# A change to a kernel

A Trainium2 kernel in raw Bass. Each change is traced through the code before it is run; then its result is given, and at the end why.

## The inputs

From the reference program:

~~~python
kernel_name = 'mk_cond_resid_d4_seqx_r2_4bebe5'
~~~

The reference program's inputs, by name, type and shape:

~~~text
x: float32 [32, 128, 2048]
cond_128: float32 [32, 128]
fside_S_0: float32 [128]
L0_cond_W0: float32 [128, 128]
L0_cond_b0: float32 [128]
L0_cond_W1: float32 [128, 128]
L0_cond_b1: float32 [128]
L0_cond_W2: float32 [128, 8]
L0_cond_b2: float32 [8]
L0_cond_weight: float32 [8, 128, 128, 1]
L0_cond_bias_k: float32 [8, 128]
L1_cond_weight: float32 [128, 32, 9]
L1_cond_c_weight: float32 [128, 128]
L2_cond_W0: float32 [128, 128]
L2_cond_b0: float32 [128]
L2_cond_W1: float32 [128, 128]
L2_cond_b1: float32 [128]
L2_cond_W2: float32 [128, 8]
L2_cond_b2: float32 [8]
L2_cond_weight: float32 [8, 128, 128, 1]
L2_cond_bias_k: float32 [8, 128]
L3_cond_W0: float32 [128, 128]
L3_cond_b0: float32 [128]
L3_cond_W1: float32 [128, 128]
L3_cond_b1: float32 [128]
L3_cond_W2: float32 [128, 8]
L3_cond_b2: float32 [8]
L3_cond_weight: float32 [8, 128, 128, 1]
L3_cond_bias_k: float32 [8, 128]
~~~

## The kernel

This version passes the check below. Parts that the changes do not touch are left out, as marked.

~~~python
import itertools
from contextlib import ExitStack
import concourse.bass as bass
from concourse import mybir
F32 = mybir.dt.float32
F32R = mybir.dt.float32r
ALU = mybir.AluOpType
ACT = mybir.ActivationFunctionType
AX_X = mybir.AxisListType.X
P = 128
B = 32
L = 2048
K = 8
PH = 4
G = 4
CG = P // G
T = L // PH
TAPS = 9
SHIFTS = 3
TAPMATS = SHIFTS * PH
# ... lines 21 to 31 stand in the diff
HALVES = 2
PER = PH // HALVES
YBUFS = 4
CONV_A = 18
LAG = 2
LAST_WAIT = 5
N_COND, N_B0, N_B1, N_W0 = 0, B, B + NL, B + 2 * NL
N_W1 = N_W0 + NL * P
N_W2 = N_W1 + NL * P
N_B2 = N_W2 + NL * K
# ... lines 42 to 49 stand in the diff
    if value > 0:
        eng.wait_ge(semaphore, value)
def cond_resid_kernel(nc, x, net, consts, mix, bias, conv, c_weight, w3, out):
    with ExitStack() as ctx:
        def sb(name, shape, dt=F32):
            return ctx.enter_context(nc.sbuf_tensor(name, shape, dt))
        def sem(name):
            return ctx.enter_context(nc.semaphore(name))
        def two(name, shape, dt=F32):
            return [sb(f"{name}{j}", shape, dt) for j in range(2)]
        x_sb = two("x_sb", [P, G, T])
        x_hi = two("x_hi", [P, PER, T], F32R)
        x_lo = two("x_lo", [P, PER, T], F32R)
        x1_hi = two("x1_hi", [P, PH, T + 2], F32R)
        x1_lo = two("x1_lo", [P, PH, T + 2], F32R)
        x2_hi = two("x2_hi", [P, G, T], F32R)
        x2_lo = two("x2_lo", [P, G, T], F32R)
        y_all = sb("y_all", [P, YBUFS, PER, T])
        a0_hi = two("a0_hi", [P, G, P], F32R)
        a0_lo = two("a0_lo", [P, G, P], F32R)
        m_hi = two("m_hi", [P, G, P], F32R)
        m_lo = two("m_lo", [P, G, P], F32R)
        a0_rep = sb("a0_rep", [P, 2, G, PAIR, P])
        m_rep = sb("m_rep", [P, 2, G, PAIR, P])
        a0_all = sb("a0_all", [P, B, P])
        m_all = sb("m_all", [P, B, P])
        conv_hi = sb("conv_hi", [P, TAPMATS, P], F32R)
        conv_lo = sb("conv_lo", [P, TAPMATS, P], F32R)
# ... lines 78 to 87 stand in the diff
        conv_f = sb("conv_f", [P, TAPMATS, P])
        cw_sb = sb("cw_sb", [P, P])
        d_sb = sb("d_sb", [P, B])
        bias_sb = sb("bias_sb", [K, NL, P])
        att3_diag = sb("att3_diag", [K, K, B])
        ones_k = sb("ones_k", [K, P])
        idle_sb = sb("idle_sb", [P, 2 * P], F32R)
        hid0 = sb("hid0", [P, NL, B])
        hid1 = sb("hid1", [P, NL, B])
        lmax = sb("lmax", [NB, 1])
        lsub = sb("lsub", [NB, K])
# ... lines 99 to 124 stand in the diff
        w1_sb = net_sb[:, N_W1:N_W1 + NL * P].rearrange("p (n m) -> p n m", n=NL)
        w2_sb = net_sb[:, N_W2:N_W2 + NL * K].rearrange("p (n k) -> p n k", n=NL)
        b2_sb, ones_sb = net_sb[0:NL, N_B2:N_B2 + K], net_sb[0:NL, N_ONES:N_ONES + NB]
        b0_sb, b1_sb = net_sb[:, N_B0:N_B0 + NL], net_sb[:, N_B1:N_B1 + NL]
        def banks(name, n):
            return ctx.enter_context(nc.psum_tensor(name, [P, n, T], F32))
# ... lines 131 to 137 stand in the diff
        bias_loaded = sem("bias_loaded")
        c_weight_loaded = sem("c_weight_loaded")
        d_ready = sem("d_ready")
        d_saved = sem("d_saved")
        d_loaded = sem("d_loaded")
        conv_loaded = sem("conv_loaded")
        e_loaded = sem("e_loaded")
        x_loaded = [sem(f"x_loaded{j}") for j in range(2)]
        x_first = [sem(f"x_first{j}") for j in range(2)]
# ... lines 147 to 151 left out
        chain = sem("chain")
        pool_chain = sem("pool_chain")
        h_made = [sem(f"h{n}_made") for n in range(2)]
        gelus = [sem(f"gelus{n}") for n in range(2)]
        logits_made = sem("logits_made")
        logits_less_max = sem("logits_less_max")
# ... lines 158 to 172 stand in the diff
        mix_out_a = sem("mix_out_a")
        c_made = sem("c_made")
        bias_out = sem("bias_out")
        c2_att_ready = sem("c2_att_ready")
        e_made = sem("e_made")
        e_out = sem("e_out")
        m_made = sem("m_made")
        m_out = sem("m_out")
# ... lines 181 to 184 left out
        x_hi_done = sem("x_hi_done")
        x_lo_done = sem("x_lo_done")
        l0_done = sem("l0_done")
        x1_hi_done = sem("x1_hi_done")
        x1_lo_done = sem("x1_lo_done")
        conv_done = sem("conv_done")
        x2_hi_done = sem("x2_hi_done")
        x2_lo_done = sem("x2_lo_done")
        y_done = sem("y_done")
        y_out = sem("y_out")
# ... lines 195 to 218 stand in the diff
            def load_half(n, h):
                sp.dma_start(x_sb[n % 2][:, PER * h:PER * (h + 1)],
                             x[n, :, PER * h:PER * (h + 1), :]).then_inc(x_first[h], DMA)
            def load(n):
                wait(sp, x_lo_done, HALVES * (n - 1))
                sp.dma_start(x_sb[n % 2][:], x[n]).then_inc(x_loaded[n % 2], DMA)
            def save(src, scratch, first, last, saved):
                sp.dma_start(scratch[first:last].rearrange("q p x -> p q x"),
                             src[:, PAIR * first:PAIR * last, :].rearrange("p (q n) m -> p q (n m)",
                                                                           n=PAIR)).then_inc(saved, DMA)
            def replicate(scratch, dst, loaded, pair, phases):
                for p in phases:
                    sp.dma_start(dst[rows(p), pair % 2].rearrange("c g n m -> c g (n m)"),
                                 scratch[pair].rearrange("(g c) x -> c g x", g=G)).then_inc(loaded[pair % 2], DMA)
            def replicate_a0(pair, phases):
                if pair < B // PAIR:
                    sp.wait_ge(a0_saved[min(pair, 1)], DMA)
                    wait(sp, a0_split, 2 * PAIR * (pair - 1))
                    replicate(a0_dram, a0_rep, a0_rep_loaded, pair, phases)
            def replicate_m(pair, phases):
                if pair < B // PAIR:
                    sp.wait_ge(m_saved[min(PAIR * pair // QUAD, 1)], DMA)
                    wait(sp, m_split, 2 * PAIR * (pair - 1))
                    replicate(m_dram, m_rep, m_rep_loaded, pair, phases)
            def store_last(p):
                k = HALVES * (B - 1) + p // PER
                if p % 2 == 0:
                    sp.wait_ge(y_out, PH * (B - 1) + p // 2 + 1)
                else:
                    sp.wait_ge(last_out, p // 2 + 1)
                sp.dma_start(out[B - 1, :, p, :], y_all[:, k % YBUFS, p % PER]).then_inc(stored[k % YBUFS], DMA)
            def store(n, h):
# ... lines 251 to 258 stand in the diff
            sp.dma_start(cw_sb[:], c_weight).then_inc(c_weight_loaded, DMA)
            for n in range(1, NL):
                sp.dma_start(mix_f[n], mix[:, n]).then_inc(mix_loaded[n], DMA)
# ... lines 262 to 281 stand in the diff
            sp.wait_ge(e_made, 1)
            sp.wait_ge(bias_out, 1)
            replicate_m(0, range(PH))
            load(3)
            sp.wait_ge(m_out, B // QUAD)
            save(m_all, m_dram, QUAD // PAIR, B // PAIR, m_saved[1])
            for n in range(B):
                part = range(PER * (n % 2), PER * (n % 2 + 1))
# ... lines 290 to 295 left out
                    store(n - 1, 1)
            for p in range(PH):
                store_last(p)
            for j in range(YBUFS):
                parts = HALVES * B // YBUFS + (j in [(HALVES * (B - 1) + h) % YBUFS for h in range(HALVES)])
                sp.wait_ge(stored[j], DMA * parts)
# ... lines 302 to 308 stand in the diff
                pe.matmul(h_ps[layer][n], w, a, start=True, stop=True).then_inc(h_made[layer], 1)
            def logits():
                pe.matmul(logits_ps[0:NB], ones_sb, b2_sb, start=True, stop=False, skip_group_check=True)
                for n in range(NL):
                    pe.wait_ge(gelus[1], n + 1)
                    mm = pe.matmul(logits_ps[rows(n)], hid1[:, n, :], w2_sb[:, n, :], start=False, stop=True,
                                   skip_group_check=True)
                mm.then_inc(logits_made, 1)
# ... lines 317 to 323 stand in the diff
                          stop=True).then_inc(att_t_made, 1)
            def fill(n):
                for _ in range(n):
                    pe.matmul(prep_ps[1][:, 0:2 * P], idle_sb[:, 0:P], idle_sb[:], start=True, stop=True)
# ... lines 328 to 357 stand in the diff
                pe.wait_ge(bias_loaded, DMA)
                pe.wait_ge(ones_set, 1)
                pe.wait_ge(att3_diag_ready, 1)
                pe.wait_ge(d_ready, 1)
                pe.matmul(c0_ps, bias_sb[:, 0, :], att_t[:, 0, :], start=True, stop=True)
                pe.matmul(att3_ps.rearrange("p k n -> p (k n)"), ones_k[:], att3_diag[:].rearrange("j k n -> j (k n)"),
                          start=True, stop=True)
                pe.matmul(c2_ps, bias_sb[:, 1, :], att_t[:, 1, :], start=True, stop=True).then_inc(c_made, 1)
            def bias_e(options):
                if 0 in options:
                    pe.wait_ge(e_loaded, DMA)
                    pe.wait_ge(c2_att_ready, 1)
                    for n in range(1, NL):
                        pe.matmul(e_ps, bias_sb[:, n, :], att_t[:, n, :], start=(n == 1), stop=False)
                for k in options:
                    mm = pe.matmul(e_ps, w3_sb[:, k, :], c2_att[:, k, :], start=False, stop=(k == K - 1))
# ... lines 374 to 383 stand in the diff
                for g in range(G):
# ... lines 385 to 392 stand in the diff
                            mm.then_inc(l0_done, 1)
                        yield
            def conv_steps(n, g):
                if n == 0 and g == 0:
# ... lines 397 to 403 stand in the diff
                for j in range(TAPMATS):
                    s, q = j // PH, j % PH
                    for w, a in ((conv_hi, x1_hi), (conv_lo, x1_hi), (conv_hi, x1_lo)):
                        mm = pe.matmul(cv_ps[:, g, :], w[rows(g), j, :], a[n % 2][rows(g), q, s:s + T],
                                       start=(i == 0), stop=(i == steps - 1))
                        i += 1
                        if i == steps:
                            mm.then_inc(conv_done, 1)
                        yield
            def out_bank(n, p):
                return (cv_ps if n == B - 1 else aux_ps)[:, p, :]
            def out_steps(n, p):
                pe.wait_ge(m_split, 2 * (n + 1))
                pe.wait_ge(x2_lo_done, PH * (n + 1))
                if n + 2 < B:
                    pe.wait_ge(x1_lo_done, PH * (n + 2) + p + 1)
                elif n + 2 == B:
                    pe.wait_ge(y_out, PH * (n - 1) + p + 1)
                i, steps = 0, 3 * G
                for g in range(G):
                    for w, a in ((m_hi, x2_hi), (m_lo, x2_hi), (m_hi, x2_lo)):
                        mm = pe.matmul(out_bank(n, p), w[n % 2][rows(p), g, :], a[n % 2][rows(p), g, :],
                                       start=(i == 0), stop=(i == steps - 1))
                        i += 1
                        if i == steps:
                            mm.then_inc(y_done, 1)
# ... lines 430 to 441 left out
                yield from conv_steps(B - 1, g)
                yield from out_steps(B - 2, g)
                for _ in range(LAST_WAIT - LAG * g):
                    yield
                yield from out_steps(B - 1, g)
            def in_turn(quads):
# ... lines 448 to 473 stand in the diff
            def gelu(layer, n):
# ... lines 475 to 498 stand in the diff
                    nc.scalar.activation(x1_hi[n % 2][:, p, 1:T + 1], aux_ps[:, p, :], ACT.Identity,
                                         bias=c0_all[:, n:n + 1]).then_inc(x1_hi_done, 1)
            def x2_out(n):
                if n == 0:
                    act.wait_ge(d_loaded, PH * DMA)
                for g in range(G):
                    act.wait_ge(conv_done, PH * n + g + 1)
                    nc.scalar.activation(x2_hi[n % 2][:, g, :], cv_ps[:, g, :], ACT.Identity,
                                         bias=d_all[:, g, n:n + 1]).then_inc(x2_hi_done, 1)
            def evacuate_y(n, phases=range(PH)):
                for p in phases:
                    k = HALVES * n + p // PER
                    if p % PER == 0:
                        wait(act, stored[k % YBUFS], DMA * (k // YBUFS))
                    act.wait_ge(y_done, PH * n + p + 1)
                    bank = cv_ps if n == B - 1 else aux_ps
                    nc.scalar.activation(y_all[:, k % YBUFS, p % PER, :], bank[:, p, :], ACT.Identity,
                                         bias=e_all[:, n:n + 1]).then_inc(y_out, 1)
# ... lines 517 to 538 stand in the diff
                    x2_out(n - 1)
                if n + 1 < B:
                    x1_out(n + 1)
                if n == 1:
                    act.wait_ge(e_out, 1)
                if 0 < n < B - 2:
# ... lines 545 to 548 left out
            evacuate_y(B - 1, range(0, PH, 2))
        @block.gpsimd
        def _(pool):
            nc.gpsimd.memset(ones_k[:], 1.0).then_inc(ones_set, 1)
            for j in range(2):
                for buf in (x1_hi[j], x1_lo[j]):
# ... lines 555 to 568 stand in the diff
                pool.wait_ge(a0_rep_loaded[pair % 2], DMA * PH * (pair // 2 + 1))
                wait(pool, l0_done, PH * (n - 1))
                nc.gpsimd.tensor_copy(a0_hi[n % 2][:], src).then_inc(a0_split, 1)
                pool.wait_ge(a0_split, 2 * n + 1)
                nc.gpsimd.tensor_tensor(a0_lo[n % 2][:], src, a0_hi[n % 2][:].bitcast(F32),
                                        ALU.subtract).then_inc(a0_split, 1)
            def split_m(n):
                pair = n // PAIR
                src = m_rep[:, pair % 2, :, n % PAIR, :]
                pool.wait_ge(m_rep_loaded[pair % 2], DMA * PH * (pair // 2 + 1))
                wait(pool, y_done, PH * (n - 1))
                nc.gpsimd.tensor_copy(m_hi[n % 2][:], src).then_inc(m_split, 1)
                pool.wait_ge(m_split, 2 * n + 1)
# ... lines 582 to 604 stand in the diff
                split_m(n)
        @block.vector
        def _(dve):
            steps = [0]
            def after(ins):
# ... lines 610 to 627 stand in the diff
                split_x_lo(n, h)
            def x1_out(n):
                for p in range(PH):
                    dve.wait_ge(x1_hi_done, PH * n + p + 1)
                    nc.vector.scalar_tensor_tensor(x1_lo[n % 2][:, p, 1:T + 1], aux_ps[:, p, :], c0_all[:, n:n + 1],
                                                   x1_hi[n % 2][:, p, 1:T + 1].bitcast(F32), ALU.add,
                                                   ALU.subtract).then_inc(x1_lo_done, 1)
            def x2_out(n):
                if n == 0:
                    dve.wait_ge(d_loaded, PH * DMA)
                for g in range(G):
                    dve.wait_ge(x2_hi_done, PH * n + g + 1)
# ... lines 640 to 703 stand in the diff
                k = HALVES * (B - 1) + p // PER
                dve.wait_ge(stored[k % YBUFS], DMA * (k // YBUFS))
                dve.wait_ge(y_done, PH * (B - 1) + p + 1)
                nc.vector.tensor_scalar(y_all[:, k % YBUFS, p % PER, :], cv_ps[:, p, :], e_all[:, B - 1:B], None,
                                        ALU.add).then_inc(last_out, 1)
_INS = ["x", "net", "consts", "mix", "bias", "conv", "c_weight", "w3"]
def kernel(**inputs):
    import numpy as np
    import concourse.bacc as bacc
    from concourse.bass_utils import run_bass_kernel_spmd
    a = {n: np.asarray(v) for n, v in inputs.items()}
    layers = ("L0", "L2", "L3")
    def stack(name, axis):
        return np.stack([a[f"{n}_cond_{name}"] for n in layers], axis=axis)
    taps = a["L1_cond_weight"].reshape(G, CG, CG, TAPS)
    conv = np.zeros((G, CG, SHIFTS, PH, PH, CG), np.float32)
    for s in range(SHIFTS):
        for q in range(PH):
            for p in range(PH):
                k = PH * (s - 1) + q - p + TAPS // 2
# ... lines 724 to 730 stand in the diff
        "net": np.concatenate([a["cond_128"].T, stack("b0", 1), stack("b1", 1), stack("W0", 1).reshape(P, NL * P),
                               stack("W1", 1).reshape(P, NL * P), stack("W2", 1).reshape(P, NL * K),
# ... lines 733 to 740 stand in the diff
        "bias": stack("bias_k", 1).reshape(K, NL * P),
        "w3": w[2].transpose(2, 0, 1).reshape(P, K * P),
        "conv": conv.reshape(P, TAPMATS, P),
        "c_weight": a["L1_cond_c_weight"].T,
    }
    nc = bacc.Bacc("TRN2", target_bir_lowering=False, num_devices=1)
    arrays, args = {}, []
    for name in _INS:
        v = np.ascontiguousarray(laid[name])
        arrays[f"in_{name}_dram"] = v
        args.append(nc.dram_tensor(f"in_{name}_dram", v.shape, mybir.dt.from_np(v.dtype), kind="ExternalInput").ap())
    args.append(nc.dram_tensor("out_dram", (B, P, PH, T), F32, kind="ExternalOutput").ap())
    cond_resid_kernel(nc, *args)
    got = run_bass_kernel_spmd(nc, [arrays], core_ids=[0]).results[0]["out_dram"]
    return np.ascontiguousarray(got.transpose(0, 1, 3, 2)).reshape(B, P, L)
~~~

## The check

Each version is built for the chip and then run in the instruction-level simulator with its race detector on. The run must end, and the outputs must be finite and agree with the reference within bounds. A version can fail by a data race, a semaphore race, a deadlock, NaN or inf, wrong values, a read of memory that it has not written, or a refusal by the build. The simulator fills memory that was never written with NaN and refuses most reads of bytes that still belong to an earlier tile.

## Change 1, to the kernel above

~~~diff
--- before.py
+++ after.py
@@ -21,11 +21,11 @@
 NL = 3
 OG = 16
 NOG = P // OG
-HO = OG // 2
-HALF_ROWS = P // 2
-ROUND = 2
-ROUNDS = NOG // ROUND
-MIXES = NL * ROUNDS
+HO = OG // G
+LANES = 4
+MIXES = NL * NOG
+BY_SCALAR = [t % 2 == 0 or t == 9 for t in range(MIXES)]
+DIAGONAL = OG * (LANES - 1) + HO
 DMA = 16
 PAIR = 2
 QUAD = 4
@@ -42,8 +42,6 @@
 N_ONES = N_B2 + K
 NB = NL * B
 NET_COLS = N_ONES + NB
-def half_rows(h):
-    return slice(HALF_ROWS * h, HALF_ROWS * (h + 1))
 def rows(g):
     return slice(CG * g, CG * (g + 1))
 def wait(eng, semaphore, value):
@@ -78,10 +76,11 @@
         c0_all = sb("c0_all", [P, B])
         d_all = sb("d_all", [P, G, B])
         e_all = sb("e_all", [P, B])
-        consts_sb = sb("consts_sb", [P, P + OG + HO + 1 + CG])
-        eye_sb, diagonal_sb = consts_sb[:, 0:P], consts_sb[:, P:P + OG]
-        mask_sb = consts_sb[:, P + OG:P + OG + HO]
-        fside_sb, eye32_sb = consts_sb[:, P + OG + HO:P + OG + HO + 1], consts_sb[:, P + OG + HO + 1:]
+        consts_sb = sb("consts_sb", [P, P + DIAGONAL + HO + 1 + CG])
+        eye_sb, diagonal_sb = consts_sb[:, 0:P], consts_sb[:, P:P + DIAGONAL]
+        mask_sb = consts_sb[:, P + DIAGONAL:P + DIAGONAL + HO]
+        fside_sb = consts_sb[:, P + DIAGONAL + HO:P + DIAGONAL + HO + 1]
+        eye32_sb = consts_sb[:, P + DIAGONAL + HO + 1:]
         a0_dram = nc.dram_tensor("a0_pairs", [B // PAIR, P, PAIR * P], F32).ap()
         d_dram = nc.dram_tensor("d_rows", [P, B], F32).ap()
         m_dram = nc.dram_tensor("m_pairs", [B // PAIR, P, PAIR * P], F32).ap()
@@ -99,26 +98,26 @@
         lexp = sb("lexp", [NB, K])
         lsum = sb("lsum", [NB, 1])
         linv = sb("linv", [NB, 1])
-        shares = sb("shares", [NB, 2, K, HO])
-        att_hi = sb("att_hi", [P, NL, B], F32R)
+        shares = sb("shares", [NB, LANES, K, HO])
+        spread = sb("spread", [P, NL, B, HO])
         att_t = sb("att_t", [K, NL, B])
         c2_sb = sb("c2_sb", [P, B])
         c2_att = sb("c2_att", [P, K, B])
-        def by_og(flat, at):
-            return flat[:, at:at + NOG * P].rearrange("p (g m) -> p g m", g=NOG)
         m_flat = m_all[:].rearrange("p n m -> p (n m)")
-        mix_f = [by_og(m_flat, NOG * P * n) for n in range(NL)]
-        mix_diagonal = [m_flat[:, NOG * P * n:NOG * P * n + NOG * (P + OG)].rearrange(
-            "p (g m) -> p g m", g=NOG)[:, :, 0:OG] for n in range(NL)]
+        mix_f, mix_diagonal = [], []
+        for flat in (m_flat[:, 0:2 * NOG * P], m_flat[:, 2 * NOG * P:], a0_rep[:].rearrange("p s g k m -> p (s g k m)")):
+            at = flat.shape[1] - NOG * P
+            mix_f.append(flat[:, at:].rearrange("p (g m) -> p g m", g=NOG))
+            mix_diagonal.append([flat[:, first - skip:first - skip + G * (P + HO)].rearrange(
+                "p (j m) -> p j m", j=G)[:, :, skip:skip + DIAGONAL]
+                for first, skip in ((at, 0), (at + G * P + LANES * OG, P + HO - DIAGONAL))])
         rep_flat = m_rep[:].rearrange("p s g k m -> p (s g k m)")
         net_sb = rep_flat[:, 0:NET_COLS]
         w3_sb = rep_flat[:, K * P:2 * K * P].rearrange("p (k m) -> p k m", k=K)
-        x2_flat = [[b[:].rearrange("p g t -> p (g t)") for b in pair] for pair in (x2_hi, x2_lo)]
-        mix_parts = [[by_og(x2_flat[half][n // 2], NOG * P * (n % 2)) for half in range(2)] for n in range(NL)]
-        def by_batch(flat, at):
-            return flat[:, at:at + B * HO].rearrange("p (b o) -> p b o", b=B)
-        spread = [[by_batch(b[:].rearrange("p j m -> p (j m)"), 0) for b in (conv_hi, conv_lo)]]
-        spread += [[by_batch(x2_flat[half][1], NOG * P + B * HO * n) for half in range(2)] for n in range(NL - 1)]
+        def x_parts(n, h):
+            if n == 1:
+                return x2_hi[1][:, PER * h:PER * (h + 1)], x2_lo[1][:, PER * h:PER * (h + 1)]
+            return x_hi[h][:], x_lo[h][:]
         a23_all = [y_all[:].rearrange("p s q t -> p (s q t)").rearrange("p (n m) -> p n m", n=B), m_all]
         cond_sb = net_sb[:, N_COND:N_COND + B]
         w0_sb = net_sb[:, N_W0:N_W0 + NL * P].rearrange("p (n m) -> p n m", n=NL)
@@ -131,7 +130,6 @@
         cv_ps = banks("cv_ps", G)
         aux_ps = banks("aux_ps", G)
         net_loaded = sem("net_loaded")
-        net1_loaded = sem("net1_loaded")
         net2_loaded = sem("net2_loaded")
         consts_loaded = sem("consts_loaded")
         mix_loaded = [sem(f"mix_loaded{n}") for n in range(NL)]
@@ -158,15 +156,12 @@
         exp_done = sem("exp_done")
         shares_ready = sem("shares_ready")
         att_made = sem("att_made")
-        att_split = sem("att_split")
         ones_set = sem("ones_set")
         idle_set = sem("idle_set")
         att3_diag_ready = sem("att3_diag_ready")
         att_t_made = sem("att_t_made")
         att_t_ready = sem("att_t_ready")
-        spread_hi = [sem(f"spread_hi{n}") for n in range(NL)]
-        spread_lo = [sem(f"spread_lo{n}") for n in range(NL)]
-        mix_split = [sem(f"mix_split{n}") for n in range(NL)]
+        spread_ready = sem("spread_ready")
         mix_made = sem("mix_made")
         mix_eyed = [sem(f"mix_eyed{n}") for n in range(NL)]
         mix_out_v = sem("mix_out_v")
@@ -195,24 +190,22 @@
         last_out = sem("last_out")
         prep_ps = [cv_ps[:, 2, :], cv_ps[:, 3, :], cv_ps[:, 0, :], cv_ps[:, 1, :]]
         RING = len(prep_ps)
-        MIX_RING = 3
-        def mix_bank(n, half):
-            return (*prep_ps, aux_ps[:, 2, :], aux_ps[:, 3, :])[2 * (n % MIX_RING) + half]
-        def mix_columns(n, half):
-            layer, j = n // ROUNDS, ROUND * OG * (n % ROUNDS)
+        mix_ps = [*prep_ps, aux_ps[:, 2, :], aux_ps[:, 3, :], aux_ps[:, 0, :]]
+        MIX_RING = len(mix_ps)
+        def mix_bank(t):
+            return mix_ps[t % MIX_RING].rearrange("p (j b o) -> p b j o", j=G, b=B)
+        def mix_columns(t):
+            layer, u = t // NOG, t % NOG
             to = a0_all if layer == 0 else a23_all[layer - 1]
-            return to[:, :, j:j + ROUND * OG].rearrange("p b (g h o) -> p h g b o", g=ROUND, h=2)[:, half]
+            return to[:, :, OG * u:OG * (u + 1)].rearrange("p b (j o) -> p b j o", j=G)
+        def mix_taken(t):
+            return mix_out_a if BY_SCALAR[t] else mix_out_v, sum(by == BY_SCALAR[t] for by in BY_SCALAR[:t + 1])
         h_ps = [[cv_ps[:, h, 0:B]] + [aux_ps[:, 2 * h + n, 0:B] for n in range(NL - 1)] for h in range(2)]
         logits_ps = cv_ps[:, 2, 0:K]
-        d_ps = aux_ps[:, 1, 128:128 + B]
-        c2_ps = aux_ps[:, 1, 256 + B:256 + 2 * B]
-        att3_ps = aux_ps[:, 0, 256:256 + K * B].rearrange("p (k n) -> p k n", k=K)
-        c0_ps = aux_ps[:, 1, 256:256 + B]
         att_ps = aux_ps[:, 0, 0:NB].rearrange("p (n b) -> p n b", b=B)
-        att_lo_ps = aux_ps[:, 0, 128:128 + NB].rearrange("p (n b) -> p n b", b=B)
         att_t_ps = aux_ps[0:K, 1, 0:NB].rearrange("k (n b) -> k n b", b=B)
-        QUAD_RING = RING - 1
-        e_ps = prep_ps[QUAD_RING][:, 0:B]
+        c0_ps, d_ps, c2_ps, e_ps = (aux_ps[:, 1, P + B * i:P + B * (i + 1)] for i in range(4))
+        att3_ps = aux_ps[:, 1, 2 * P:2 * P + K * B].rearrange("p (k n) -> p k n", k=K)
         block = ctx.enter_context(nc.Block())
         @block.sync
         def _(sp):
@@ -251,8 +244,7 @@
                 k = HALVES * n + h
                 sp.wait_ge(y_out, PH * n + PER * (h + 1))
                 sp.dma_start(out[n, :, PER * h:PER * (h + 1), :], y_all[:, k % YBUFS]).then_inc(stored[k % YBUFS], DMA)
-            sp.dma_start(net_sb[:, :N_W0 + P], net[:, :N_W0 + P]).then_inc(net_loaded, DMA)
-            sp.dma_start(net_sb[:, N_W0 + P:N_W1], net[:, N_W0 + P:N_W1]).then_inc(net1_loaded, DMA)
+            sp.dma_start(net_sb[:, :N_W1], net[:, :N_W1]).then_inc(net_loaded, DMA)
             sp.dma_start(net_sb[:, N_W1:], net[:, N_W1:]).then_inc(net2_loaded, DMA)
             sp.dma_start(mix_f[0], mix[:, 0]).then_inc(mix_loaded[0], DMA)
             sp.dma_start(consts_sb[:], consts).then_inc(consts_loaded, DMA)
@@ -262,20 +254,21 @@
             sp.dma_start(bias_sb[:], bias.rearrange("k (n m) -> k n m", n=NL)).then_inc(bias_loaded, DMA)
             load_half(0, 0)
             load_half(0, 1)
+            sp.dma_start(w3_sb, w3.rearrange("p (k m) -> p k m", k=K)).then_inc(e_loaded, DMA)
             sp.dma_start(conv_f[:], conv).then_inc(conv_loaded, DMA)
-            sp.dma_start(w3_sb, w3.rearrange("p (k m) -> p k m", k=K)).then_inc(e_loaded, DMA)
-            sp.wait_ge(mix_out_v, ROUNDS)
-            sp.wait_ge(mix_out_a, ROUNDS)
+            sp.wait_ge(d_ready, 1)
+            sp.dma_start(d_dram, d_sb[:]).then_inc(d_saved, DMA)
+            sp.wait_ge(*mix_taken(NOG - 2))
+            sp.wait_ge(*mix_taken(NOG - 1))
             save(a0_all, a0_dram, 0, 1, a0_saved[0])
             replicate_a0(0, range(PH))
             load(1)
-            sp.wait_ge(d_ready, 1)
-            sp.dma_start(d_dram, d_sb[:]).then_inc(d_saved, DMA)
             save(a0_all, a0_dram, 1, B // PAIR, a0_saved[1])
             load(2)
             sp.wait_ge(d_saved, DMA)
             for p in range(PH):
                 sp.dma_start(d_all[rows(p)], d_dram.rearrange("(g c) b -> c g b", g=G)).then_inc(d_loaded, DMA)
+            sp.wait_ge(mix_made, MIXES)
             replicate_a0(1, range(PH))
             sp.wait_ge(m_out, 1)
             save(m_all, m_dram, 0, QUAD // PAIR, m_saved[0])
@@ -302,7 +295,7 @@
         @block.tensor
         def _(pe):
             def hidden(layer, n):
-                pe.wait_ge(net2_loaded if layer else net1_loaded if n else net_loaded, DMA)
+                pe.wait_ge(net2_loaded if layer else net_loaded, DMA)
                 if layer:
                     pe.wait_ge(gelus[0], n + 1)
                 w, a = (w1_sb[:, n, :], hid0[:, n, :]) if layer else (w0_sb[:, n, :], cond_sb)
@@ -317,7 +310,7 @@
             def attention():
                 pe.wait_ge(consts_loaded, DMA)
                 pe.wait_ge(shares_ready, 1)
-                pe.matmul(att_ps.rearrange("p n b -> p (n b)"), shares[:].rearrange("q h k o -> q (h k o)"),
+                pe.matmul(att_ps.rearrange("p n b -> p (n b)"), shares[:].rearrange("q c k o -> q (c k o)"),
                           eye_sb[0:NB, 0:NB], start=True, stop=True).then_inc(att_made, 1)
                 bias_d()
                 pe.matmul(att_t_ps.rearrange("k n b -> k (n b)"), shares[:, 0, :, 0], eye_sb[0:NB, 0:NB], start=True,
@@ -328,30 +321,29 @@
             def bias_d():
                 pe.wait_ge(c_weight_loaded, DMA)
                 pe.matmul(d_ps, cw_sb[:], cond_sb, start=True, stop=True)
-            def mixture(n):
-                layer, j = n // ROUNDS, n % ROUNDS
-                wait(pe, mix_out_v, n + 1 - MIX_RING)
-                wait(pe, mix_out_a, n + 1 - MIX_RING)
-                (w_hi, w_lo), (a_hi, a_lo) = mix_parts[layer], spread[layer]
-                for k, (w, a) in enumerate(((w_hi, a_hi), (w_lo, a_hi), (w_hi, a_lo))):
-                    if j == 0:
-                        pe.wait_ge(mix_split[layer], min(k, 1) + 1)
-                        pe.wait_ge((spread_hi, spread_lo)[k // 2][layer], 1)
-                    for i in range(ROUND):
-                        for h in range(2):
-                            mm = pe.matmul(mix_bank(n, h)[:, B * HO * i:B * HO * (i + 1)],
-                                           w[half_rows(h), ROUND * j + i, :],
-                                           a[half_rows(h)].rearrange("p b o -> p (b o)"), start=(k == 0 and i == 0),
-                                           stop=(k == 2), skip_group_check=True)
-                mm.then_inc(mix_made, 1)
+            def mixtures(first):
+                layer, h = first // NOG, first % NOG // LANES
+                pe.wait_ge(mix_eyed[layer], 2)
+                pe.wait_ge(spread_ready, layer + 1)
+                for j in range(G):
+                    for c in range(LANES):
+                        t = first + c
+                        if j == 0 and MIX_RING <= t:
+                            pe.wait_ge(*mix_taken(t - MIX_RING))
+                        elif j == 0 and t == MIX_RING - 1:
+                            pe.wait_ge(spread_ready, NL)
+                        mm = pe.matmul(mix_ps[t % MIX_RING][:, P * j:P * (j + 1)], mix_f[layer][rows(c), G * h + j, :],
+                                       spread[rows(c), layer].rearrange("p b o -> p (b o)"), start=True, stop=True)
+                        if j == G - 1:
+                            mm.then_inc(mix_made, 1)
             def quad_product(m):
                 if m == 0:
-                    pe.wait_ge(mix_out_v, MIXES)
-                    pe.wait_ge(mix_out_a, MIXES)
-                wait(pe, m_out, m + 1 - QUAD_RING)
+                    pe.wait_ge(*mix_taken(MIXES - 2))
+                    pe.wait_ge(*mix_taken(MIXES - 1))
+                wait(pe, m_out, m + 1 - RING)
                 for k in range(QUAD):
                     n = QUAD * m + k
-                    mm = pe.matmul(prep_ps[m % QUAD_RING][:, P * k:P * (k + 1)], a23_all[0][:, n, :],
+                    mm = pe.matmul(prep_ps[m % RING][:, P * k:P * (k + 1)], a23_all[0][:, n, :],
                                    a23_all[1][:, n, :], start=True, stop=True)
                 mm.then_inc(m_made, 1)
             def biases():
@@ -374,10 +366,7 @@
                 return mm
             def layer0_steps(n, p):
                 if n == 0 and p == 0:
-                    pe.wait_ge(spread_lo[NL - 1], 1)
-                    pe.wait_ge(att_t_ready, 1)
-                    pe.wait_ge(c2_att_ready, 1)
-                    pe.wait_ge(bias_out, 1)
+                    pe.wait_ge(e_out, 1)
                 pe.wait_ge(a0_split, 2 * (n + 1))
                 wait(pe, y_out, PH * (n - 3) + p + 1)
                 i, steps = 0, 3 * G
@@ -385,8 +374,9 @@
                     h = g // PER
                     if g % PER == 0:
                         pe.wait_ge(x_lo_done, HALVES * n + h + 1)
-                    for w, a in ((a0_hi, x_hi), (a0_lo, x_hi), (a0_hi, x_lo)):
-                        mm = pe.matmul(aux_ps[:, p, :], w[n % 2][rows(p), g, :], a[h][rows(p), g % PER, :],
+                    hi, lo = x_parts(n, h)
+                    for w, a in ((a0_hi, hi), (a0_lo, hi), (a0_hi, lo)):
+                        mm = pe.matmul(aux_ps[:, p, :], w[n % 2][rows(p), g, :], a[rows(p), g % PER, :],
                                        start=(i == 0), stop=(i == steps - 1))
                         i += 1
                         if i == steps:
@@ -397,7 +387,6 @@
                     pe.wait_ge(conv_split, 2)
                     pe.wait_ge(zero_cols, 4)
                     pe.wait_ge(m_out, B // QUAD)
-                    pe.wait_ge(e_out, 1)
                 pe.wait_ge(x1_lo_done, PH * (n + 1))
                 wait(pe, x2_lo_done, PH * (n - 1) + g + 1)
                 i, steps = 0, 3 * TAPMATS
@@ -448,26 +437,28 @@
                 while sum([next(q, True) is None for q in quads]):
                     pass
             pe.wait_ge(idle_set, 1)
-            fill(8)
+            fill(7)
             for n in range(NL):
                 hidden(0, n)
             for n in range(NL):
                 hidden(1, n)
             logits()
-            fill(7)
+            fill(8)
             attention()
-            for n in range(MIXES):
-                mixture(n)
+            mixtures(0)
+            mixtures(LANES)
             biases()
+            mixtures(2 * LANES)
+            mixtures(3 * LANES)
+            mixtures(4 * LANES)
+            bias_e(range(0, 4))
+            mixtures(5 * LANES)
+            bias_e(range(4, K)).then_inc(e_made, 1)
             for m in range(4):
                 quad_product(m)
-            bias_e(range(0, 4))
             in_turn([layer0_steps(0, p) for p in range(PH)])
-            quad_product(4)
-            quad_product(5)
-            bias_e(range(4, K)).then_inc(e_made, 1)
-            quad_product(6)
-            quad_product(7)
+            for m in range(4, B // QUAD):
+                quad_product(m)
             in_turn([lane(g) for g in range(G)])
         @block.scalar
         def _(act):
@@ -475,24 +466,19 @@
                 bias, to = ((b0_sb, hid0), (b1_sb, hid1))[layer]
                 act.wait_ge(h_made[layer], n + 1)
                 nc.scalar.activation(to[:, n, :], h_ps[layer][n], ACT.Gelu, bias=bias[:, n:n + 1]).then_inc(gelus[layer], 1)
-            def mix_evacuate(n):
-                act.wait_ge(mix_made, n + 1)
-                nc.scalar.activation(mix_columns(n, 1),
-                                     mix_bank(n, 1).rearrange("p (g b o) -> p g b o", g=ROUND, b=B),
-                                     ACT.Identity).then_inc(mix_out_a, 1)
+            def mix_evacuate(t):
+                act.wait_ge(mix_made, t + 1)
+                nc.scalar.activation(mix_columns(t), mix_bank(t), ACT.Identity).then_inc(mix_out_a, 1)
             for layer in range(2):
                 for n in range(NL):
                     gelu(layer, n)
             act.wait_ge(logits_less_max, 1)
             nc.scalar.activation(lexp[:], lsub[:], ACT.Exp, accum_out=lsum[:]).then_inc(exp_done, 1)
-            def split_x_hi(n, h):
-                act.wait_ge((x_loaded[1] if n else x_first[h]), DMA)
-                wait(act, l0_done, PH * n)
-                wait(act, x_hi_done, (HALVES * n + h) * n)
-                nc.scalar.activation(x_hi[h][:], x_sb[n][:, PER * h:PER * (h + 1)], ACT.Identity).then_inc(x_hi_done, 1)
-            def split_mix_hi(n):
-                act.wait_ge(mix_eyed[n], 1)
-                nc.scalar.activation(mix_parts[n][0], mix_f[n], ACT.Identity).then_inc(mix_split[n], 1)
+            def split_second_x_hi(h):
+                act.wait_ge(x_loaded[1], DMA)
+                act.wait_ge(x_hi_done, HALVES + h)
+                nc.scalar.activation(x_parts(1, h)[0], x_sb[1][:, PER * h:PER * (h + 1)],
+                                     ACT.Identity).then_inc(x_hi_done, 1)
             def x1_out(n, phases=range(PH)):
                 for p in phases:
                     act.wait_ge(l0_done, PH * n + p + 1)
@@ -517,22 +503,19 @@
             def m_evacuate(m):
                 act.wait_ge(m_made, m + 1)
                 nc.scalar.activation(m_all[:, QUAD * m:QUAD * (m + 1), :].rearrange("p n m -> p (n m)"),
-                                     prep_ps[m % QUAD_RING], ACT.Identity).then_inc(m_out, 1)
-            split_mix_hi(1)
-            split_mix_hi(2)
-            for n in range(MIXES):
-                mix_evacuate(n)
-            split_x_hi(0, 0)
-            split_x_hi(0, 1)
-            for m in range(4):
-                m_evacuate(m)
+                                     prep_ps[m % RING], ACT.Identity).then_inc(m_out, 1)
+            for t in range(MIXES):
+                if BY_SCALAR[t]:
+                    mix_evacuate(t)
+            m_evacuate(0)
+            split_second_x_hi(0)
+            m_evacuate(1)
+            split_second_x_hi(1)
+            m_evacuate(2)
+            m_evacuate(3)
             act.wait_ge(bias_out, 1)
-            x1_out(0, range(0, PER))
-            m_evacuate(4)
-            x1_out(0, range(PER, PH))
-            m_evacuate(5)
-            split_x_hi(1, 1)
-            for m in range(6, B // QUAD):
+            x1_out(0)
+            for m in range(4, B // QUAD):
                 m_evacuate(m)
             for n in range(B):
                 if 0 < n:
@@ -555,14 +538,15 @@
                     nc.gpsimd.memset(buf[:, :, 0:T + 2:T + 1].bitcast(F32), 0.0).then_inc(zero_cols, 1)
             def add_identity(n):
                 pool.wait_ge(mix_loaded[n], DMA)
-                nc.gpsimd.tensor_tensor(mix_diagonal[n], mix_diagonal[n],
-                                        diagonal_sb.unsqueeze(1).to_broadcast([P, NOG, OG]),
-                                        ALU.add).then_inc(mix_eyed[n], 1)
-            def split_mix_lo(n):
-                pool.wait_ge(mix_eyed[n], 1)
-                pool.wait_ge(mix_split[n], 1)
-                nc.gpsimd.tensor_tensor(mix_parts[n][1], mix_f[n], mix_parts[n][0].bitcast(F32),
-                                        ALU.subtract).then_inc(mix_split[n], 1)
+                for diagonal in mix_diagonal[n]:
+                    nc.gpsimd.tensor_tensor(diagonal, diagonal, diagonal_sb.unsqueeze(1).to_broadcast([P, G, DIAGONAL]),
+                                            ALU.add).then_inc(mix_eyed[n], 1)
+            def split_first_x(h):
+                pool.wait_ge(x_first[h], DMA)
+                src, (hi, lo) = x_sb[0][:, PER * h:PER * (h + 1)], x_parts(0, h)
+                nc.gpsimd.tensor_copy(hi, src).then_inc(x_hi_done, 1)
+                pool.wait_ge(x_hi_done, h + 1)
+                nc.gpsimd.tensor_tensor(lo, src, hi.bitcast(F32), ALU.subtract).then_inc(x_lo_done, 1)
             def split_a0(n):
                 pair = n // PAIR
                 src = a0_rep[:, pair % 2, :, n % PAIR, :]
@@ -582,23 +566,21 @@
                 nc.gpsimd.tensor_tensor(m_lo[n % 2][:], src, m_hi[n % 2][:].bitcast(F32),
                                         ALU.subtract).then_inc(m_split, 1)
             pool.wait_ge(consts_loaded, DMA)
-            add_identity(0)
-            split_mix_lo(0)
-            add_identity(1)
-            add_identity(2)
-            split_mix_lo(1)
-            split_mix_lo(2)
+            pool.wait_ge(shares_ready, 1)
+            for n in range(1, NL):
+                add_identity(n)
+            for h in range(HALVES):
+                split_first_x(h)
+            split_a0(0)
+            split_a0(1)
             pool.wait_ge(conv_loaded, DMA)
             for q in range(PH):
                 centre = conv_f[:, PH + q, rows(q)]
                 nc.gpsimd.tensor_tensor(centre, centre, eye32_sb, ALU.add).then_inc(pool_chain, 1)
             pool.wait_ge(pool_chain, PH)
-            pool.wait_ge(mix_made, ROUNDS)
             nc.gpsimd.tensor_copy(conv_hi[:], conv_f[:]).then_inc(conv_split, 1)
             pool.wait_ge(conv_split, 1)
             nc.gpsimd.tensor_tensor(conv_lo[:], conv_f[:], conv_hi[:].bitcast(F32), ALU.subtract).then_inc(conv_split, 1)
-            split_a0(0)
-            split_a0(1)
             for n in range(B):
                 if n + 2 < B:
                     split_a0(n + 2)
@@ -610,18 +592,19 @@
                 steps[0] += 1
                 ins.then_inc(chain, 1)
                 dve.wait_ge(chain, steps[0])
-            def mix_evacuate(n):
-                dve.wait_ge(mix_made, n + 1)
-                nc.vector.tensor_copy(mix_columns(n, 0),
-                                      mix_bank(n, 0).rearrange("p (g b o) -> p g b o", g=ROUND,
-                                                               b=B)).then_inc(mix_out_v, 1)
+            def mix_evacuate(t):
+                dve.wait_ge(mix_made, t + 1)
+                nc.vector.tensor_copy(mix_columns(t), mix_bank(t)).then_inc(mix_out_v, 1)
             def split_x_lo(n, h):
                 dve.wait_ge(x_hi_done, HALVES * n + h + 1)
-                nc.vector.tensor_tensor(x_lo[h][:], x_sb[n % 2][:, PER * h:PER * (h + 1)], x_hi[h][:].bitcast(F32),
+                wait(dve, x_lo_done, (HALVES + h) * (n == 1))
+                hi, lo = x_parts(n, h)
+                nc.vector.tensor_tensor(lo, x_sb[n % 2][:, PER * h:PER * (h + 1)], hi.bitcast(F32),
                                         ALU.subtract).then_inc(x_lo_done, 1)
             def split_x_hi(n, h):
                 dve.wait_ge(x_loaded[n % 2], DMA * ((n + 1) // 2 if n % 2 else n // 2))
-                wait(dve, l0_done, PH * n)
+                wait(dve, l0_done, PH * (n if n > 2 else 1))
+                dve.wait_ge(x_hi_done, HALVES * n + h)
                 nc.vector.tensor_copy(x_hi[h][:], x_sb[n % 2][:, PER * h:PER * (h + 1)]).then_inc(x_hi_done, 1)
             def split_x(n, h):
                 split_x_hi(n, h)
@@ -640,64 +623,57 @@
                     nc.vector.scalar_tensor_tensor(x2_lo[n % 2][:, g, :], cv_ps[:, g, :], d_all[:, g, n:n + 1],
                                                    x2_hi[n % 2][:, g, :].bitcast(F32), ALU.add,
                                                    ALU.subtract).then_inc(x2_lo_done, 1)
-            def spread_part(layer, half):
-                src = (att_ps, att_lo_ps)[half][:, layer, :]
-                nc.vector.tensor_tensor(spread[layer][half], src.unsqueeze(2).to_broadcast([P, B, HO]),
-                                        mask_sb.unsqueeze(1).to_broadcast([P, B, HO]),
-                                        ALU.mult).then_inc((spread_hi, spread_lo)[half][layer], 1)
+            def spread_shares(layer):
+                nc.vector.tensor_tensor(spread[:, layer], att_ps[:, layer, :].unsqueeze(2).to_broadcast([P, B, HO]),
+                                        mask_sb.unsqueeze(1).to_broadcast([P, B, HO]), ALU.mult).then_inc(spread_ready, 1)
             nc.vector.memset(idle_sb[:].bitcast(F32), 0.0).then_inc(idle_set, 1)
             dve.wait_ge(logits_made, 1)
             after(nc.vector.tensor_reduce(lmax[:], logits_ps[0:NB], AX_X, ALU.max))
             nc.vector.tensor_tensor(lsub[:], logits_ps[0:NB], lmax[:].to_broadcast([NB, K]),
                                     ALU.subtract).then_inc(logits_less_max, 1)
-            dve.wait_ge(mix_eyed[0], 1)
-            nc.vector.tensor_copy(mix_parts[0][0], mix_f[0]).then_inc(mix_split[0], 1)
+            dve.wait_ge(consts_loaded, DMA)
+            dve.wait_ge(mix_loaded[0], DMA)
+            for diagonal in mix_diagonal[0]:
+                nc.vector.tensor_tensor(diagonal, diagonal, diagonal_sb.unsqueeze(1).to_broadcast([P, G, DIAGONAL]),
+                                        ALU.add).then_inc(mix_eyed[0], 1)
             dve.wait_ge(exp_done, 1)
             after(nc.vector.reciprocal(linv[:], lsum[:]))
-            nc.vector.tensor_scalar(shares[:], lexp[:].unsqueeze(1).unsqueeze(3).to_broadcast([NB, 2, K, HO]), linv[:],
+            nc.vector.tensor_scalar(shares[:], lexp[:].unsqueeze(1).unsqueeze(3).to_broadcast([NB, LANES, K, HO]), linv[:],
                                     None, ALU.mult).then_inc(shares_ready, 1)
-            dve.wait_ge(consts_loaded, DMA)
             dve.wait_ge(att_made, 1)
-            spread_part(0, 0)
-            nc.vector.tensor_copy(att_hi[:], att_ps).then_inc(att_split, 1)
-            dve.wait_ge(att_split, 1)
-            nc.vector.tensor_tensor(att_lo_ps, att_ps, att_hi[:].bitcast(F32), ALU.subtract).then_inc(att_split, 1)
-            dve.wait_ge(att_split, 2)
-            spread_part(0, 1)
-            spread_part(1, 0)
-            spread_part(1, 1)
+            for layer in range(NL):
+                spread_shares(layer)
             dve.wait_ge(att_t_made, 1)
             nc.vector.tensor_copy(att_t[:], att_t_ps).then_inc(att_t_ready, 1)
             nc.vector.tensor_tensor(att3_diag[:], att_t_ps[:, 2, :].unsqueeze(1).to_broadcast([K, K, B]),
                                     eye_sb[0:K, 0:K].unsqueeze(2).to_broadcast([K, K, B]),
                                     ALU.mult).then_inc(att3_diag_ready, 1)
             nc.vector.tensor_scalar(d_sb[:], d_ps, fside_sb, None, ALU.add).then_inc(d_ready, 1)
-            mix_evacuate(0)
-            spread_part(2, 0)
-            mix_evacuate(1)
-            spread_part(2, 1)
-            for n in range(2, MIXES):
-                mix_evacuate(n)
-            split_x_lo(0, 0)
-            split_x_lo(0, 1)
+            for t in range(2 * LANES):
+                if not BY_SCALAR[t]:
+                    mix_evacuate(t)
             dve.wait_ge(c_made, 1)
             nc.vector.tensor_copy(c0_all[:], c0_ps).then_inc(bias_out, 1)
             after(nc.vector.tensor_copy(c2_sb[:], c2_ps))
             nc.vector.tensor_tensor(c2_att[:], att3_ps, c2_sb[:].unsqueeze(1).to_broadcast([P, K, B]),
                                     ALU.mult).then_inc(c2_att_ready, 1)
-            split_x_hi(1, 0)
+            for t in range(2 * LANES, MIXES):
+                if not BY_SCALAR[t]:
+                    mix_evacuate(t)
+            dve.wait_ge(e_made, 1)
+            nc.vector.tensor_copy(e_all[:], e_ps).then_inc(e_out, 1)
+            split_x_lo(1, 0)
+            split_x_lo(1, 1)
             dve.wait_ge(bias_out, 1)
             x1_out(0)
-            split_x_lo(1, 0)
-            split_x_lo(1, 1)
-            dve.wait_ge(e_made, 1)
-            nc.vector.tensor_copy(e_all[:], e_ps).then_inc(e_out, 1)
+            split_x(2, 0)
+            split_x(2, 1)
             for n in range(B + 1):
                 if 0 < n:
                     x2_out(n - 1)
                 if n + 1 < B:
                     x1_out(n + 1)
-                if n + 2 < B:
+                if 2 < n + 2 < B:
                     split_x(n + 2, 0)
                     split_x(n + 2, 1)
             for p in range(1, PH, 2):
@@ -724,7 +700,7 @@
                 if 0 <= k < TAPS:
                     conv[:, :, s, q, p, :] = taps[:, :, :, k].transpose(0, 2, 1)
     def by_columns(m):
-        return m.reshape(K, NOG, 2, HO, P).transpose(2, 0, 3, 1, 4).reshape(P, NOG, P)
+        return m.reshape(K, 2, LANES, G, HO, P).transpose(2, 0, 4, 1, 3, 5).reshape(P, NOG, P)
     w = [a[f"{n}_cond_weight"][..., 0] for n in layers]
     laid = {
         "x": a["x"].reshape(B, G, CG, T, PH).transpose(0, 4, 2, 1, 3).reshape(B, P, G, T),
@@ -733,8 +709,9 @@
                                np.concatenate([np.concatenate([stack("b2", 0), np.eye(NL, dtype=np.float32).repeat(B, 1)],
                                                               axis=1),
                                                np.zeros((P - NL, K + NB), np.float32)])], axis=1),
-        "consts": np.concatenate([np.eye(P, dtype=np.float32), np.eye(OG, dtype=np.float32).reshape(2, 1, HO, OG).repeat(K, 1).reshape(P, OG),
-                                  np.tile(np.eye(HO, dtype=np.float32), (2 * K, 1)),
+        "consts": np.concatenate([np.eye(P, dtype=np.float32), np.eye(LANES * OG, DIAGONAL, dtype=np.float32).reshape(
+                                      LANES, 1, OG, DIAGONAL)[:, :, :HO].repeat(K, 1).reshape(P, DIAGONAL),
+                                  np.tile(np.eye(HO, dtype=np.float32), (LANES * K, 1)),
                                   a["fside_S_0"].reshape(P, 1),
                                   np.tile(np.eye(CG, dtype=np.float32), (G, 1))], axis=1),
         "mix": np.stack([by_columns(w[0]), by_columns(w[1].transpose(0, 2, 1)), by_columns(w[2])], axis=1),
~~~

### Trace

1. Hunks in diff order.
 - Constants: HO=4, LANES=4, MIXES=24, `BY_SCALAR`, DIAGONAL=52; `half_rows` goes.
 - `consts_sb` grows from 185 to 217 columns.
 - `shares` becomes [96,4,8,4]; new fp32 `spread` [128,3,32,4]; `att_hi` goes.
 - `mix_f` moves inside `m_all` and `a0_rep`; `x_parts` puts batch 1 in `x2_hi[1]`/`x2_lo[1]`.
 - Semaphores: `net1_loaded`, `att_split`, `spread_hi/lo`, `mix_split` go; `spread_ready` comes.
 - PSUM: mix ring of 7 banks; `c0_ps`, `d_ps`, `c2_ps`, `e_ps`, `att3_ps` all in aux bank 1.
 - SP order; PE `mixtures`, quad ring 4, `e_out` moved to layer 0; ACT, Pool and DVE orders; host layouts.

2. Host layout. `by_columns` gives partition (c,k,o) and group (h,j), for output column 64h+16c+4j+o. `mixtures` writes `P * j:P * (j + 1)` of unit t with u=4h+c. `mix_columns` writes `OG * u` plus 4j+o, the same column. Free size is 4·32·4=512, one bank. For first=20: layer 2, h=1, units 4..7. Correct.

3. Diagonal. The identity needs m = 64h+16c+4j+o. For h=0 the flat offset is at+132j+16c+o, and 16c+o reaches 51, so 52 columns suffice. For h=1 the start is at+512+64, and skip is 132-52=80. With at=1024 the slice is 1520..2048, exactly the end. Host rows `eye(64, 52)`, first 4 of each 16, put the one at 16c+o. The two regions reach 1471 and start at 1600, so they are disjoint and need no wait between them. The shares sum to one over k, so the identity is added once.

4. Does `m_all` destroy its own inputs? `mix_f[0]` is columns 1024:2048 and `mix_f[1]` is 3072:4096; layer 2 output goes to `m_all`. Unit 16 is evacuated after `act.wait_ge(mix_made, t + 1)`, that is 17. The Trainium skill (TensorE: Matmul & The Clock Gate) states that matmuls complete in program order, so all layer 0 and 1 reads are over. `mix_f[2]` is `a0_rep` 1024:2048, slot 1. `replicate_a0(0)` writes slot 0 only, and `replicate_a0(1)` follows `sp.wait_ge(mix_made, MIXES)`. Closed.

5. Mix ring. t=0..5 use cv2, cv3, cv0, cv1, aux2, aux3; t=6 uses aux0, which holds `att_ps`. That write waits `spread_ready` 3, after the last read. t=7 reuses bank 0 after `mix_taken(0)` = (mix_out_a,1). t=16 waits `mix_taken(9)`: scalar units 0,2,4,6,8,9 give 6, the order ACT issues them. t=23 waits unit 16: scalar count 0,2,4,6,8,9,10,12,14,16 = 10. Earlier tenants of the banks: `logits_ps` is read before `shares_ready`; the hidden banks before the gelu counts. Closed.

6. Can concurrent row tiles write one bank? The Trainium skill (PSUM) warns of an error for different row tiles in one bank. For each j, c=0..3 go to four banks, and a bank changes row tile only after its evacuation (t=0 lane 0, t=7 lane 3, with the `mix_taken` wait). Each matmul of a bank has start=True on its own 128 columns and nothing accumulates, so clearing bits does no harm.

7. Aux bank 1: `att_t` 0:96, c0 128, d 160, c2 192, e 224 to 255, att3 256:512. `biases` waits `att3_diag_ready` and `d_ready`, both after the DVE reads. `bias_e` waits `c2_att_ready`, the last DVE read of c0, c2 and att3. Between the two halves of `bias_e` only `mixtures(20)` runs, which never touches aux1, so the open e sum keeps its bits. Layer 0 then waits `e_out`. The mix banks aux0, aux2, aux3 were drained by the waits for units 22 and 23 in `quad_product(0)`.

8. Start-up cycles? DVE: 1,3,5,7 evacuated, then `c_made`, which PE reaches after `mixtures(4)`. That call needs only unit 0 from ACT and the three spreads. `mixtures(8)` needs units 1..4; `mixtures(12)` units 5..8; `mixtures(16)` units 9..12; `mixtures(20)` units 13..16. `bias_e` needs `e_loaded`, issued early by SP. `e_made` precedes the quads; DVE waits it after unit 23. Nothing loops.

9. SP waits `d_ready`, then units 6 and 7 (four each), enough for all eight a0 units. `load(1)` follows, and `load(2)` waits `x_lo_done` 2 from Pool. Pool needs only `consts_loaded`, `shares_ready`, mix loads, x loads and its own copies before that. `split_a0(0)` needs `replicate_a0(0)`, earlier on SP. ACT runs `m_evacuate(0)`, then needs `x_loaded[1]`, already issued. PE quads 0..3 need no evacuation with ring 4; quad 4 waits `m_out` 1, and ACT evacuates it after `x1_out(0)`. SP `load(3)` waits `x_lo_done` 4, produced by DVE after `e_out`. No cycle.

10. x counters. Pool makes `x_hi_done` 1,2 and `x_lo_done` 1,2. ACT waits 2 then 3 and makes 3,4. DVE `split_x_lo(1,h)` waits `x_hi_done` 3,4 and `x_lo_done` 2,3. `split_x_hi(2,0)` waits `x_hi_done` 4 and `l0_done` 4, since `x_hi` was last read by batch 0. For n=3 it waits 12, after batch 2. Each threshold can be met by one set of increments only. The loop guard `2 < n + 2` avoids a second split of batch 2.

11. `x2_hi[1]` reuse: batch 1 data sits there until layer 0 of batch 1. ACT overwrites it after `conv_done` for batch 1, and conv waits `x1_lo_done` 8, after that layer 0. `x2_lo[1]` is written after `x2_hi_done`. Closed.

12. `replicate_m(0)` overwrites slot 0, which holds `net_sb` (934 columns, under 1024). It follows `e_made`, behind every PE reader, and the gelus that read biases. `w3_sb` is slot 1 and its last reader precedes `e_made`. The conv buffers no longer hold spreads, so losing Pool's `mix_made` wait is harmless.

13. Space: the large buffers (x, x1, x2, y) come to 114816 bytes, a0/m splits 16384, the two rep buffers 16384, a0_all and m_all 32768, conv_hi/lo 12288, conv_f 6144. The rest, with consts 868 and spread 1536, is 10800. Total 209584 against about 212,800. It fits with about 3,200 left.

14. Operand legality: mix operands are both fp32 in SBUF on the same 32 rows; ACT and DVE read one PSUM tensor each; Pool touches SBUF only. `spread_shares` has one PSUM input. Accuracy rises, since full fp32 replaces the hi/lo products.

15. No fault found. The riskiest new access is `mix_f[2]` inside `a0_rep`, together with inputs in `m_all` under the layer 2 output; `sp.wait_ge(mix_made, MIXES)` and the evacuation wait on `mix_made` close them. The lane body is partly left out but not altered. The forecast is a pass.

Verdict before the run: it passes the check (chance of passing: 87 in 100).

### Result

The version failed with a data race.

~~~text
PsumBankConflict: PSUM bank conflict (core 0): PE WRITE(aux_ps) and the earlier Activation READ(aux_ps) both use PSUM bank 4, partitions 0-31, and nothing orders them: the earlier instruction is Activation instruction #27 and engine PE is only synchronized with Activation instructions through #26.
Prior Instruction I-9627 : ACT Activation wait:S[l0_done]>=1 out=[dt.float32r@x1_hi0_set+1:[[2056, 128], [1, 512]]] in=[dt.float32@aux_ps_set:[[2048, 128], [1, 512]], dt.float32@c0_all_set:[[32, 128], [1, 1]], 1, 0] func=ActivationFunctionType.Identity  update:S[x1_hi_done]++1
Current Instruction I-816 :  PE Matmult wait:S[x_lo_done]>=3 out=[dt.float32@aux_ps_set:[[2048, 128], [1, 512]]] in=[dt.float32r@x2_hi1_set:[[2048, 32], [1, 512]], dt.float32r@a0_hi1_set:[[512, 32], [1, 128]]] start_tensor_calc=True stop_tensor_calc=False tile_size=(32, 128) tile_position=(0, 0) 
~~~

## Trying a fix

The message sets the batch 1 layer 0 matmul (`x2_hi1`, `x_lo_done` at least 3) against ACT's batch 0 read of `aux_ps` bank 4 into `x1_hi0`. `layer0_steps` waits on `y_out` only from n = 3. Before the change DVE ran `x1_out(0)` before `split_x_lo(1, 0)`, so `x_lo_done` 3 implied that the bank was drained. The change moved `split_x_lo(1, 0)` ahead of `x1_out(0)`, and that implication went. The same slip stands at n = 2: `split_x(2, 0)` now precedes `x1_out(1)`. The repair must hold each phase until the previous batch's two reads end. `x1_lo_done` covers both, since DVE waits `x1_hi_done` first. Waiting on PE keeps the early splits; moving them back would undo part of the change.

~~~diff
--- before.py
+++ after.py
@@ -369,4 +369,6 @@
                     pe.wait_ge(e_out, 1)
                 pe.wait_ge(a0_split, 2 * (n + 1))
+                if 0 < n < 3:
+                    pe.wait_ge(x1_lo_done, PH * (n - 1) + p + 1)
                 wait(pe, y_out, PH * (n - 3) + p + 1)
                 i, steps = 0, 3 * G
~~~

For n = 1 the wait asks for counts 1 to 4, for n = 2 counts 5 to 8; each implies that ACT and DVE have read that phase. From n = 3 `y_out` gives the order through `out_steps`. Deadlock is unlikely: the old order already implied at least these counts, and both `x1_out` calls need only earlier matmuls. No space is added. The remaining risk is a second fault in the reordered start, hidden so far, or in the left-out lane lines. Chance of passing: 88 in 100.

The patched version passed the check.

The pass bears out the lost order at the bank named. The patched version was not run on a chip. The patch cures the fault: each phase waits for its own bank's reads, and the early splits stay. The batch 2 half was not tested alone, and left-out lane lines may already cover it. Putting the batch 1 splits back behind `x1_out(0)` would order batch 1 too, but undo part of the change.

## Why change 1 failed

A matmul may overwrite a PSUM bank only after every engine has finished reading the old sums. The direct guard vanishes on the first batches, so DVE's program order carried the rule. The Trainium skill (PSUM) says that an overlapping access raises `PSUM_COLLISION` and corrupts reads; an early `start=True` write also destroys batch 0 sums. A chip run could be harmed.

The trace in hindsight. Step 10 holds for the x buffers but stopped short. It checked `x_hi_done` and `x_lo_done` only as guards of those buffers and closed with "Each threshold can be met by one set of increments only". It never asked what else `x_lo_done` 3 had been ordering.

Step 9 noted that ACT evacuates quad 4 after `x1_out(0)`, while PE quads 0..3 need no evacuation, but looked only for cycles. Step 11 followed batch 1's layer 0 reads of `x2_hi[1]`, not its writes to `aux_ps`. Step 15's "No fault found" was therefore false, and it named the wrong riskiest access.

The printed code showed the lost guard, though the lane lines that put batch 1's layer 0 ahead of the first conv wait on `x1_lo_done` are left out: for n=1, `y_out` asks -8+p+1, a wait that vanishes. The ring going from `QUAD_RING` 3 to `RING` 4 also lowers the last quad's wait from `m_out` 5, which followed ACT's first two batch 0 reads, to 4, which precedes them all.

To carry over. When a producer is moved earlier on its engine, list each wait on its semaphore and check every buffer and PSUM bank the waiter then overwrites, especially on first trips where the direct guard is zero or negative.
